# A change to a kernel

A Trainium2 kernel in raw Bass. Each change is traced through the code before it is run; then its result is given, and at the end why.

## The inputs

From the reference program:

~~~python
kernel_name = 'mk_adaln_d2_jaxref_r8_c3ef0d'
~~~

The reference program's inputs, by name, type and shape:

~~~text
L0_attn_x: float32 [8, 512, 128]
L0_attn_Wqkv: float32 [128, 384]
L0_attn_bqkv: float32 [384]
L0_attn_Wout: float32 [128, 128]
L0_attn_bout: float32 [128]
L0_ffn_w_gate: float32 [352, 128]
L0_ffn_w_up: float32 [352, 128]
L0_ffn_w_down: float32 [128, 352]
L0_c: float32 [8, 128]
L0_wmod: float32 [128, 768]
L1_attn_w_qkv: float32 [384, 128]
L1_attn_b_qkv: float32 [384]
L1_attn_w1_write: float32 [64, 128]
L1_attn_w2_write: float32 [64, 128]
L1_attn_w1_read: float32 [64, 128]
L1_attn_w2_read: float32 [64, 128]
L1_attn_w_out: float32 [128, 128]
L1_attn_b_out: float32 [128]
L1_attn_decay_logits: float32 [16]
L1_attn_bias_scale: float32 [16]
L1_ffn_w1_w: float32 [512, 128]
L1_ffn_w1_s: float32 [512]
L1_ffn_w2_w: float32 [512, 128]
L1_ffn_w2_s: float32 [512]
L1_ffn_h1_w: float32 [512, 512]
L1_ffn_h1_s: float32 [512]
L1_ffn_h2_w: float32 [512, 512]
L1_ffn_h2_s: float32 [512]
L1_ffn_w3_w: float32 [128, 512]
L1_ffn_w3_s: float32 [128]
L1_c: float32 [8, 128]
L1_wmod: float32 [128, 768]
~~~

## The kernel

This version passes the check below. Parts that the changes do not touch are left out, as marked.

~~~python
from contextlib import ExitStack
import concourse.bass as bass
import numpy as np
from concourse import mybir
F32 = mybir.dt.float32
F16 = mybir.dt.float16
BF16 = mybir.dt.bfloat16
I32 = mybir.dt.int32
ACT = mybir.ActivationFunctionType
ALU = mybir.AluOpType
AX = mybir.AxisListType
P = 128
B, T, D = 8, 512, 128
NT = T // P
FF = 352
HID = 512
NO = HID // P
H, DH = 16, 8
NL = 6
# ... lines 20 to 24 left out
def tiles(ap, n=NT):
    return ap.rearrange("p (t c) -> p t c", t=n)
def over(ap, n):
    return ap.rearrange("p (o c) -> p o c", o=1).to_broadcast([ap.shape[0], n, ap.shape[1]])
def each(ap, n):
    return ap.rearrange("p (c o) -> p c o", o=1).to_broadcast([ap.shape[0], ap.shape[1], n])
# ... lines 31 to 33 left out
class Chip:
    def __init__(self, nc, ctx):
        self.nc, self.ctx = nc, ctx
        self.pe, self.dve, self.act, self.pool, self.sp = nc.tensor, nc.vector, nc.scalar, nc.gpsimd, nc.sync
# ... lines 38 to 40 left out
    def sb(self, name, cols, dt=F32, rows=P, at=None):
        return (at or self.ctx).enter_context(self.nc.sbuf_tensor(name, [rows, cols], dt))[:, :]
    def banks(self, i, n):
        return self.psum[:, i * 512:(i + n) * 512]
    def signals(self, stage, names, at=None):
        return [(at or self.ctx).enter_context(self.nc.semaphore(f"{stage}_{n}")) for n in names.split()]
# ... lines 47 to 57 left out
        sb = c.sb
        self.X = sb("X", B * T)
        self.ident, self.identh, self.maskh, self.neghalf = sb("ident", P), sb("identh", P, BF16), sb("maskh", P, BF16), sb("neghalf", P)
        self.chan = {n: sb(n, B) for n in ("ca0", "sa0", "ca1", "sa1", "cb1", "sb1")}
        self.rows = {2: sb("rows2", B * len(GROUPS[2]) * D)}
# ... lines 63 to 70 left out
def norm_dve(dve, sh, b, xh, sig, free=()):
# ... lines 72 to 104 left out
def prepare(c, t, sh):
    pe, dve, act, pool, sp, bank = c.pe, c.dve, c.act, c.pool, c.sp, c.bank
    own = ExitStack()
    with own:
# ... lines 109 to 112 left out
        sb = lambda *a, **k: c.sb(*a, at=own, **k)
# ... lines 114 to 126 left out
        parts, mid = (sb(n, len(order) * D, dt=BF16, rows=W3) for n in ("parts", "mid"))
        pick = sb("pick", B, dt=BF16, rows=W3)
        part = lambda n: full[:, order.index(n) * D:(order.index(n) + 1) * D]
# ... lines 130 to 240 left out
def attention0(c, t, sh):
    pe, dve, act, pool, sp, bank = c.pe, c.dve, c.act, c.pool, c.sp, c.bank
    own = ExitStack()
    with own:
        sb = lambda *a, **k: c.sb(*a, at=own, **k)
# ... lines 246 to 252 left out
        s_pv, s_out, s_rsum, s_proj, s_Y, s_add, s_bias = c.signals("1", "pv out rsum proj Y add bias", own)
# ... lines 254 to 259 left out
        psA, psS, psP, psO, psY = bank[0:2], bank[2:4], bank[4:6], bank[6], bank[7]
# ... lines 261 to 455 left out
def quantise_dve(dve, src, n, tmps, s_step, k, before=(), before_tmps=()):
    amax, scale, inv, u, w = (x[:, 0:m] for x, m in zip(tmps, (n, n, n, n * 16, n * 16)))
# ... lines 458 to 460 left out
    dve.tensor_reduce(amax, tiles(src, n), AX.X, ALU.max, apply_absolute_value=True).then_inc(s_step, 1)
# ... lines 462 to 488 left out
def quantise_pool(pool, dst, n, tmps, s_step, k, s_out, before=()):
    scale, u = tmps[1][:, 0:n], tmps[3][:, 0:n * 16]
# ... lines 491 to 494 left out
def ffn0(c, t, sh):
    pe, dve, act, pool, sp, bank = c.pe, c.dve, c.act, c.pool, c.sp, c.bank
    own = ExitStack()
    with own:
        sb = lambda *a, **k: c.sb(*a, at=own, **k)
        FP = 3 * P
        HALVES = 2 * B
        s_w, s_pad = c.signals("2", "w pad")
        s_wstep, s_wq, s_wturn, s_wT = c.signals("2", "wstep wq wturn wT")
# ... lines 504 to 521 left out
        half = lambda x: h_[x // 2 % 2][:, x % 2 * 2 * FF:(x % 2 + 1) * 2 * FF]
# ... lines 523 to 538 left out
        def rows_dve(b):
# ... lines 540 to 551 left out
            dve.tensor_scalar(sh.ve, tiles(sh.mv)[:, :, 1], EPS, None, ALU.add).then_inc(s_ve, 1)
# ... lines 553 to 562 left out
        def rows_pool(b):
# ... lines 564 to 575 left out
            pool.tensor_tensor(tiles(m), tiles(xh), over(sh.row("cb0", b), NT), ALU.mult).then_inc(s_hm, 1)
            pool.wait_ge(s_hm, 2 * b + 1)
            pool.tensor_tensor(tiles(m), tiles(m), over(sh.row("sb0", b), NT), ALU.add).then_inc(s_hm, 1)
# ... lines 579 to 597 left out
        def hidden_act(b):
# ... lines 599 to 602 left out
            act.activation(xqT, psT, ACT.Copy).then_inc(s_xqT, 1)
# ... lines 604 to 635 left out
        def on_pe():
            def weights_pe():
                for k, n in enumerate(names):
                    yield from blank(9)
                    pe.wait_ge(s_wq, k + 1)
# ... lines 641 to 676 left out
        def on_act():
            def weights_act():
                for k, n in enumerate(names):
                    yield from blank(10)
                    act.wait_ge(s_wturn, k + 1)
                    act.activation(wT[n], psH[k % 2][:, 0:FP], ACT.Copy).then_inc(s_wT, 1)
                    yield
            def keep_tile(x, i):
# ... lines 685 to 687 left out
                act.activation(hqT[i], psH[i][:, 0:FP], ACT.Copy).then_inc(s_kept, 1)
# ... lines 689 to 701 left out
        def on_dve():
            def residual(b):
# ... lines 704 to 706 left out
                dve.tensor_tensor(tiles(Y), tiles(psY), over(sh.row("gb0", b), NT), ALU.mult).then_inc(s_Y, 1)
# ... lines 708 to 725 left out
        def on_pool():
            first(rows_pool, hidden_pool, weights_pool)
            for x in range(HALVES + 1):
# ... lines 729 to 739 left out
                if x < HALVES:
# ... lines 741 to 747 left out
def attention1(c, t, sh):
    nc, pe, dve, act, pool, sp, bank = c.nc, c.pe, c.dve, c.act, c.pool, c.sp, c.bank
    own = ExitStack()
    with own:
        sb = lambda *a, **k: c.sb(*a, at=own, **k)
        SCALE = float(DH) ** -0.5
# ... lines 754 to 764 stand in the diff
        SEG = NT + NP
        MAX_UNIT = 2.0 ** 15
# ... lines 767 to 772 stand in the diff
        s_LT, s_raw, s_dec32, s_rawlo, s_d16, s_dlo = c.signals("3", "LT raw dec32 rawlo d16 dlo")
        s_wstd, s_wline = c.signals("3", "wstd wline")
        s_fetch = c.signals("3", "fetch0 fetch1 fetch2 fetch3")
        s_inc, s_wq, s_own, s_ra, s_off, s_rb, s_rc, s_mx = c.signals("3", "inc wq own ra off rb rc mx")
        s_split, s_mT, s_mrow = c.signals("3", "split mT mrow")
        s_mset = c.signals("3", "mset0 mset1")
# ... lines 779 to 806 stand in the diff
        mrow = [sb(f"mrow{i}", P, dt=F16, rows=3 * G * NT) for i in range(2)]
        mleft, ident16 = sb("mleft", G * NT), sb("ident16", P, dt=F16)
        oS, O, oT = (sb(n, T) for n in ("oS", "O", "3oT"))
        Y = oT
        rs = sb("rs", 4 * NT)
        lg, bs = sb("lg", H), sb("bs", H)
        lgc, bsc = sb("lgc", 1, rows=NR), sb("bsc", 1, rows=NR)
        psD, psX, psDT, psXT, psO, psA = bank[0], c.banks(1, 2), bank[3], c.banks(4, 2), bank[6], bank[7]
        psM = psXT[0:3 * G * NT, NP * P:(NP + 1) * P]
# ... lines 816 to 827 stand in the diff
            return next((b for b in range(B) if rows_slot(b) + after == n), None)
        def sides(make):
            begun = {b: make(b) for b in range(1, B)}
            def go(n):
                for b in begun:
                    if n >= H * (b - 1) - AHEAD:
                        step(begun[b])
            for n in range(-AHEAD, 0):
                go(n)
            return go
        def on_sp():
            for dst, src in ((wqkv, t["wqkv1"]), (bqk, t["bqk1"]), (wl, t["wl"])):
                sp.dma_start(dst, src).then_inc(s_w, 16)
            for dst, src in ((lg, t["lg"].partition_broadcast(P)), (lgc, t["lgc"]), (bs, t["bs"].partition_broadcast(P)), (bsc, t["bsc"]), (wo, t["wo1"])):
                sp.dma_start(dst, src).then_inc(s_wb, 16)
            def blocks(n, p, r0, r1):
                return scr[n][p][r0:r1].rearrange("r h t -> (r h) t")
            def keep_std(b):
                p = b % 2
                sp.wait_ge(s_std, 2 * b + 2)
                if b >= 2:
# ... lines 849 to 855 stand in the diff
                    sp.dma_start(blocks("a", p, 0, 2 * DH)[:, off[a]:off[a + 1]].rearrange("(k p) t -> p k t", k=2), s4[:, 2:4, 0:P * a]).then_inc(s_wstd, 16)
                    sp.dma_start(blocks("a", p, 2 * DH, 3 * DH)[:, off[a]:off[a + 1]], s4[:, 2, 0:P * a]).then_inc(s_wstd, 16)
            def keep_lines(b):
# ... lines 859 to 878 stand in the diff
                sp.dma_start(QO[g % RING][R_LINES:R_MAX, :], mrow[g % 2]).then_inc(s_mset[g % 2], 16)
            sp.wait_ge(s_zero, 1 + 4 * RING)
            for i in range(RING):
                sp.dma_start(KB[i][R_LINES:R_MAX, :], units).then_inc(s_ones, 16)
                for x in range(2):
# ... lines 884 to 890 stand in the diff
            fetch(1)
            keep_std(1)
            for g in range(GROUPS_):
# ... lines 894 to 902 stand in the diff
            yield from blank(3)
            pe.wait_ge(s_xh, b + 1)
# ... lines 905 to 945 left out
        def operands_dve(b):
# ... lines 947 to 957 left out
            dve.tensor_scalar(nmean, tiles(sh.mv)[:, :, 0], -1.0, None, ALU.mult)
            dve.tensor_scalar(sh.ve, tiles(sh.mv)[:, :, 1], EPS, None, ALU.add).then_inc(s_ve, 1)
            yield from blank(10)
            dve.wait_ge(s_sq, b + 1)
            dve.tensor_reduce(n2.rearrange("p (s h) -> p s h", s=8), sq.rearrange("p (s i h) -> p s h i", s=8, i=NL), AX.X, ALU.add).then_inc(s_n2, 1)
# ... lines 963 to 967 left out
            for j in range(2):
                ps, hi, lo = psA[0:NR, :], part(raw, 2 - 2 * j), part(raw, 3 - 2 * j)
                dve.wait_ge(s_raw, 2 * b + j + 1)
                if j == 0:
# ... lines 972 to 980 stand in the diff
        def operands_act(b):
            yield from blank(3)
# ... lines 983 to 985 left out
            for i in range(NT):
                a_ = act.activation(xh[:, i * D:(i + 1) * D], sh.x(b)[:, i * D:(i + 1) * D], ACT.Identity, bias=shift[:, i:i + 1], scale=sh.rstd[:, i:i + 1])
            a_.then_inc(s_xh, 1)
# ... lines 989 to 992 left out
            act.activation(hT[:, 1:T + 1], psA, ACT.Identity, bias=sh.chan["sa1"][:, b:b + 1], scale=sh.chan["ca1"][:, b:b + 1]).then_inc(s_hT, 1)
            yield
            for j in range(2):
                act.wait_ge(s_qkmm, 2 * b + j + 1)
                if j == 0 and b:
                    act.wait_ge(s_L, b)
# ... lines 999 to 1007 stand in the diff
                act.wait_ge(s_line, 2 * b + s + 1)
                if s == 0 and b:
                    act.wait_ge(s_mult, 2 * b)
                    act.wait_ge(s_dlo, 2 * b)
                act.activation(part(cp, s), psA, ACT.Copy).then_inc(s_cp, 1)
                yield
            yield from blank(6)
# ... lines 1015 to 1025 stand in the diff
            pool.wait_ge(s_ve, b + 1)
            if b:
                pool.wait_ge(s_xh, b)
# ... lines 1029 to 1032 left out
            for j in range(2):
# ... lines 1034 to 1036 left out
                pool.tensor_copy(part(std, 2 * j), x32[j]).then_inc(s_hi, 1)
                pool.wait_ge(s_hi, 2 * b + j + 1)
                pool.tensor_tensor(part(std, 2 * j + 1), x32[j], part(std, 2 * j), ALU.subtract).then_inc(s_std, 1)
                yield
            yield from blank(2)
            points = cp.rearrange("p (t f c h) -> p t f c h", t=NT, f=4, c=4)
            Mv = M.rearrange("p (s w i h) -> p s w i h", s=8, w=2, i=NL)
# ... lines 1044 to 1046 left out
            for j in range(2):
                p1, p2 = points[:, :, 2 * j], points[:, :, 2 * j + 1]
                for x, i0 in ((0, 0), (1, 3), (2, 5)):
                    n = 3 - x
                    one = lambda q: q[:, :, x:x + 1, :].to_broadcast([P, NT, n, H])
                    to = Mv[:, NT * j:NT * (j + 1), :, i0:i0 + n, :]
# ... lines 1053 to 1063 left out
            pool.tensor_tensor(Lv[:, r, 2], Mv[:, r, 1, 3], Mv[:, r, 0, 3], ALU.subtract)
            pool.tensor_tensor(Lv[:, r, 3], Mv[:, r, 1, 2], Mv[:, r, 0, 2], ALU.subtract).then_inc(s_L, 1)
            pool.wait_ge(s_L, b + 1)
            if b:
                pool.wait_ge(s_d16, 2 * b)
# ... lines 1069 to 1071 left out
            for i in range(3):
                for k, (x_, y_) in enumerate(((rn, rn), (nh, n2))):
# ... lines 1074 to 1078 left out
                pool.wait_ge(s_newton, 12 * b + 4 * i + 4)
                if i < 2:
                    yield
# ... lines 1082 to 1090 stand in the diff
                i, h = place(n)
                return x[i][:, h * T + a * P:h * T + (a + 1) * P]
            def decayed(n, k, a):
                i, h = place(n)
                at = h * KX + off[a] + k * P
                return KA[i][:, at:at + P]
            def incidences(n):
                if n % G == 0:
                    pe.wait_ge(s_fetch[n // G % RING], 64 * (n // H + 1))
# ... lines 1100 to 1113 stand in the diff
                for x, (k, a) in enumerate(BY_ROW):
                    m = pe.matmul(psX[:, x * P:(x + 1) * P], block(QO, n, a), decayed(n, k, a), start=True, stop=True, skip_group_check=True)
                m.then_inc(s_off, 1)
            def incidences_by_key(n):
# ... lines 1118 to 1131 stand in the diff
                if n:
                    pe.wait_ge(s_expo, n)
                for x, (k, a) in enumerate(PAIRS):
                    m = pe.matmul(psXT[:, x * P:(x + 1) * P], decayed(n, k, a), block(QO, n, a), start=True, stop=True, skip_group_check=True)
                m.then_inc(s_offT, 1)
            def turn_maxima(g):
                pe.wait_ge(s_split, 5 * (g + 1))
                if g:
                    pe.wait_ge(s_mrow, g)
                pe.matmul(psM, m16[g % 2], ident16, start=True, stop=True).then_inc(s_mT, 1)
            def values(q, k):
                b = q // 4
                if k == 0:
                    pe.wait_ge(s_expd, G * (q + 1))
                    pe.wait_ge(s_expo, G * (q + 1))
                    if q:
                        pe.wait_ge(s_O, q)
                at, first = k * P, NT + sum(NT - 1 - x for x in range(k))
                for c0, c1, e0 in ((at, at + P, at), (at + P, T, first * P)):
                    if c0 < c1:
# ... lines 1152 to 1158 stand in the diff
            def turn_out(q):
                pe.wait_ge(s_oS, q + 1)
                for i in range(NT):
                    m = pe.transpose(psO[:, i * P:(i + 1) * P], oS[:, i * P:(i + 1) * P], sh.ident)
# ... lines 1163 to 1177 left out
                    m = pe.matmul(psA[:, i * D:(i + 1) * D], oT[:, i * P:(i + 1) * P], wo, start=True, stop=True)
                m.then_inc(s_proj, 1)
            pe.wait_ge(s_w, 48)
            pe.wait_ge(s_wb, 80)
# ... lines 1182 to 1217 stand in the diff
                if b is not None:
                    turn_rows(b)
                b = rows_at(n, 1)
# ... lines 1221 to 1235 stand in the diff
                dve.tensor_reduce(tiles(mo[g % 2][:, x * NT * NT:(x + 1) * NT * NT])[:, :, 0], tiles(psD), AX.X, ALU.max).then_inc(s_ra, 1)
            def largest_below(n):
                g, x = divmod(n, G)
                to = tiles(mo[g % 2][:, x * NT * NT:(x + 1) * NT * NT])
                dve.wait_ge(s_off, n + 1)
                dve.tensor_reduce(to[:, 2:4, 1:3], psX[:, 0:T].rearrange("p (a k c) -> p a k c", a=2, k=2), AX.X, ALU.max).then_inc(s_rb, 1)
                dve.tensor_reduce(mo[g % 2][:, x * NT * NT + 5:x * NT * NT + 16:10], tiles(psX[:, T:NP * P], 2), AX.X, ALU.max).then_inc(s_rc, 1)
                if x == G - 1:
                    dve.wait_ge(s_rc, n + 1)
                    if g >= 2:
                        dve.wait_ge(s_split, 5 * (g - 1))
                    dve.tensor_reduce(mx[g % 2], tiles(mo[g % 2], G * NT), AX.X, ALU.max).then_inc(s_mx, 1)
            def normalise(q):
                g4 = q % 4
                pv = psO.rearrange("p (i j e) -> p i j e", i=NT, j=4)
                rv = rs.rearrange("p (i j o) -> p i j o", i=NT, j=4)
                dve.wait_ge(s_oT, q + 1)
                dve.reciprocal(rv, pv[:, :, :, DH:DH + 1]).then_inc(s_rcp, 1)
                dve.wait_ge(s_rcp, q + 1)
                if g4 == 0 and q:
                    dve.wait_ge(s_OT, q // 4)
                dve.tensor_tensor(O.rearrange("p (i j e) -> p i j e", i=NT, j=H)[:, :, 4 * g4:4 * g4 + 4, :],
                                  pv[:, :, :, 0:DH], rv.to_broadcast([P, NT, 4, DH]), ALU.mult).then_inc(s_O, 1)
            def residual(b):
# ... lines 1260 to 1262 left out
                dve.tensor_tensor(tiles(Y), tiles(psA), over(sh.row("ga1", b), NT), ALU.mult).then_inc(s_Y, 1)
            dve.memset(units, MAX_UNIT).then_inc(s_zero, 1)
            for i in range(RING):
                for x in (QO, KB, KC, KA):
                    dve.memset(x[i].bitcast(I32), 0).then_inc(s_zero, 1)
            dve.wait_ge(s_sig, 1)
# ... lines 1269 to 1276 stand in the diff
            dve.tensor_scalar(bqk[:, 0:1], bqk[:, 0:1], SCALE, None, ALU.mult)
            dve.tensor_copy(ident16, sh.ident)
# ... lines 1279 to 1318 stand in the diff
                act.wait_ge(s_offT, n + 1)
                if n >= NE:
                    act.wait_ge(s_pv, (n - NE) // G + 1)
# ... lines 1322 to 1328 stand in the diff
                    act.wait_ge(s_mset[g % 2], 16 * (g // 2))
                act.activation(mrow[g % 2], psM, ACT.Copy).then_inc(s_mrow, 1)
            def gather(q):
                act.wait_ge(s_pv, q + 1)
                if q:
                    act.wait_ge(s_oT, q)
                act.activation(oS, psO, ACT.Copy).then_inc(s_oS, 1)
            def keep_rows(b):
# ... lines 1337 to 1339 left out
                act.activation(oT, psA, ACT.Copy).then_inc(s_rows, 1)
            act.wait_ge(s_wb, 80)
            act.activation(lg, lg, ACT.Sigmoid)
            act.activation(lgc, lgc, ACT.Sigmoid).then_inc(s_sig, 1)
            act.wait_ge(s_clamp, 1)
            act.activation(lg, lg, ACT.Ln)
            act.activation(lgc, lgc, ACT.Ln).then_inc(s_ln, 1)
            act.wait_ge(s_ln, 1)
# ... lines 1348 to 1373 stand in the diff
                done = 5 * g
                pool.wait_ge(s_mx, g + 1)
                if g >= 2:
                    pool.wait_ge(s_mT, g - 1)
                pool.tensor_scalar(mleft, mx[g % 2], -1.0 / MAX_UNIT, None, ALU.mult).then_inc(s_split, 1)
                pool.wait_ge(s_split, done + 1)
                pool.tensor_copy(parts[0], mleft).then_inc(s_split, 1)
                pool.wait_ge(s_split, done + 2)
                pool.tensor_tensor(mleft, mleft, parts[0], ALU.subtract).then_inc(s_split, 1)
                pool.wait_ge(s_split, done + 3)
                pool.tensor_copy(parts[1], mleft).then_inc(s_split, 1)
                pool.wait_ge(s_split, done + 4)
                pool.tensor_tensor(parts[2], mleft, parts[1], ALU.subtract).then_inc(s_split, 1)
            flag = dict(allow_small_or_imprecise_dtypes=True)
            pool.iota(Dq, pattern=[[1, P]], base=0, channel_multiplier=0, **flag)
            pool.iota(Dk, pattern=[[-1, KX // 2]], base=KX // 2, channel_multiplier=0, **flag)
            for x in past:
                g_ = pool.memset(x, 1.0)
            g_.then_inc(s_past, 1)
            pool.iota(D0[1], pattern=[[1, P]], base=0, channel_multiplier=-1, **flag)
# ... lines 1394 to 1410 stand in the diff
                    pool.wait_ge(s_bias, b + 1)
                    pool.tensor_tensor(sh.x(b), sh.x(b), Y, ALU.add).then_inc(s_add, 1)
# ... lines 1413 to 1418 left out
def ffn1(c, t, sh, out):
    pe, dve, act, pool, sp, bank = c.pe, c.dve, c.act, c.pool, c.sp, c.bank
    own = ExitStack()
    with own:
        sb = lambda *a, **k: c.sb(*a, at=own, **k)
        s_w, s_wa = c.signals("4", "w wa")
        s_whi, s_wlo, s_wmax, s_some, s_any, s_flag, s_seen = c.signals("4", "whi wlo wmax some any flag seen")
        norm = c.signals("4", "stats aggr ve rstd xh")
        s_stats, s_aggr, s_ve, s_rstd, s_xh = norm
        s_xT, s_h32, s_hhi, s_hlo = c.signals("4", "xT h32 hhi hlo")
        s_gate, s_up, s_sil, s_gated, s_hid, s_gelu, s_hi, s_lo = c.signals("4", "gate up sil gated hid gelu hi lo")
        s_proj, s_Y, s_add, s_store = c.signals("4", "proj Y add store")
        width = {"w1": HID, "w2": HID, "h1": NO * HID, "h2": NO * HID, "w3": NO * D}
# ... lines 1432 to 1439 left out
        Y = sb("4Y", T)
        psT, psY, ps = bank[0], bank[1], bank[2:8]
# ... lines 1442 to 1460 left out
        def on_sp():
            for n in ("w1", "w2"):
                sp.dma_start(w32[n], t[n]).then_inc(s_w, 16)
            for n in ("h1", "w3"):
                sp.dma_start(tiles(w32[n]), t[n].rearrange("(k p) o -> p k o", p=P)).then_inc(s_w, 16)
            for n in sc:
                sp.dma_start(sc[n], t[n]).then_inc(s_w, 16)
            for b in range(B):
                sp.wait_ge(s_add, b + 1)
                sp.dma_start(out[b:b + 1].rearrange("o (t p) c -> p (o t) c", p=P), tiles(sh.x(b))).then_inc(s_store, 16)
# ... lines 1471 to 1480 left out
        def normed_dve(b):
# ... lines 1482 to 1488 left out
            dve.tensor_tensor(hT[p][1], h32[p], hT[p][0], ALU.subtract).then_inc(s_hlo, 1)
            yield
        def normed_act(b):
# ... lines 1492 to 1496 left out
            act.activation(hT[p][0], h32[p], ACT.Copy).then_inc(s_hhi, 1)
# ... lines 1498 to 1502 left out
        def on_pe():
# ... lines 1504 to 1521 left out
            def rows(x, k, at=0, n=T):
                return [y[:, k * T + at:k * T + at + n] for y in x]
            for pair in range(B // 2):
                side = both(normed_pe, pair + 1)
                for s in range(2):
                    b = 2 * pair + s
                    for o in range(NO):
# ... lines 1529 to 1532 left out
                        passes(ps[bank_of(pair, k)], [(column(wt["w1"], 0, o), hT[s])]).then_inc(s_gate, 1)
                        emptied(pe, pair, k + 1)
                        passes(ps[bank_of(pair, k + 1)], [(column(wt["w2"], 0, o), hT[s])]).then_inc(s_up, 1)
                        step(side)
                for l, w in enumerate(("h1", "h2")):
                    for s in range(2):
                        for o in range(NO):
# ... lines 1540 to 1543 left out
                            passes(ps[bank_of(pair, k)], [(column(wt[w], j, o), rows(act_[s][l], j)) for j in range(NO)]).then_inc(s_hid, 1)
# ... lines 1545 to 1555 left out
        def on_act():
            act.dma_start(tiles(w32["h2"]), t["h2"].rearrange("(k p) o -> p k o", p=P)).then_inc(s_wa, 16)
# ... lines 1558 to 1560 left out
            for n, i in pieces:
                act.activation(wt[n][0][:, i:i + HID], w32[n][:, i:i + HID], ACT.Copy).then_inc(s_whi, 1)
                step(side, 2)
            step(side, 24)
            def split(pair, layer, s, o):
                f = split_of(pair, layer, s, o)
                act.wait_ge(s_gated, 8 * pair + 4 * s + o + 1) if layer == 0 else act.wait_ge(s_gelu, 16 * pair + 8 * (layer - 1) + 4 * s + o + 1)
                act.activation(act_[s][layer % 2][0][:, o * T:(o + 1) * T], f32_[f % 3], ACT.Copy).then_inc(s_hi, 1)
            for pair in range(B // 2):
                side = both(normed_act, pair + 1)
                for s in range(2):
                    for o in range(NO):
# ... lines 1573 to 1576 left out
                        act.activation(g_[(8 * pair + n) % 3], ps[bank_of(pair, 2 * n)], ACT.Silu, scale=sc["w1s"][:, o:o + 1]).then_inc(s_sil, 1)
# ... lines 1578 to 1581 left out
                for l, scale in enumerate(("h1s", "h2s")):
                    for s in range(2):
                        for o in range(NO):
# ... lines 1585 to 1587 left out
                            act.activation(f32_[f % 3], ps[bank_of(pair, 16 + n)], ACT.Gelu, scale=sc[scale][:, o:o + 1]).then_inc(s_gelu, 1)
# ... lines 1589 to 1591 left out
        def on_dve():
            side = both(normed_dve, 0)
            for j, (n, i) in enumerate(pieces):
                hi, lo, full = (x[:, i:i + HID] for x in (*wt[n], w32[n]))
                dve.wait_ge(s_whi, j + 1)
                dve.tensor_tensor(lo, full, hi, ALU.subtract).then_inc(s_wlo, 1)
# ... lines 1598 to 1606 left out
            dve.tensor_scalar(flag, any_, 0.0, None, ALU.is_gt).then_inc(s_flag, 1)
            def split(pair, layer, s, o):
# ... lines 1609 to 1611 left out
                dve.tensor_tensor(lo, f32_[f % 3], hi, ALU.subtract).then_inc(s_lo, 1)
            for pair in range(B // 2):
                side = both(normed_dve, pair + 1)
                for s in range(2):
                    for o in range(NO):
# ... lines 1617 to 1623 left out
                        dve.scalar_tensor_tensor(f32_[f % 3], ps[bank_of(pair, 2 * n + 1)], sc["w2s"][:, o:o + 1], g_[(8 * pair + n) % 3], ALU.mult, ALU.mult).then_inc(s_gated, 1)
# ... lines 1625 to 1631 left out
                for s in range(2):
# ... lines 1633 to 1636 left out
                    dve.tensor_tensor(tiles(Y), tiles(psY), over(sh.row("gb1", b), NT), ALU.mult).then_inc(s_Y, 1)
# ... lines 1638 to 1697 left out
~~~

## The check

Each version is built for the chip and then run in the instruction-level simulator with its race detector on. The run must end, and the outputs must be finite and agree with the reference within bounds. A version can fail by a data race, a semaphore race, a deadlock, NaN or inf, wrong values, a read of memory that it has not written, or a refusal by the build. The simulator fills memory that was never written with NaN and refuses most reads of bytes that still belong to an earlier tile. The race detector takes semaphore waits and drains, with what follows from them, as order. Queue order serves between TensorE's matmuls and transposes, except in the row-tile case below; on another engine it does not order a compute instruction's write after an earlier compute instruction's read, whatever the distance. It also counts as data races, when nothing orders them, two engines on one PSUM bank and 32-partition quadrant, reads included; two matmuls from different row tiles of one tiling mode into one bank and quadrant; and two Pool instructions in which different Q7 cores both read or both write the same 16 partitions, the cores being counted from each operand's start partition. A wait on an engine's compute instruction covers its earlier compute instructions. Most reads of SBUF or PSUM bytes last written under another tensor's name are refused, padding included.

## Change 1, to the kernel above

~~~diff
--- before.py
+++ after.py
@@ -754,11 +754,13 @@
         NR, KX = NL * H, T * (NT - 1) // 2
         VH = DH + 1
         NP4 = 4 * 4 * H
-        HEADS, G, RING, LAG = B * H, 4, 4, 8
+        HEADS, G, RING, LAG, NV = B * H, 4, 4, 8, 3
         GROUPS_ = HEADS // G
         LAST = HEADS + LAG + 4 * G
-        R_STD, R_DEC, R_LINES = 3 * DH, 3 * DH + 3 * NL, 3 * DH + 6 * NL
+        R_NEAR = 3 * NL
+        R_STD, R_DEC, R_LINES = R_NEAR + 3 * DH, R_NEAR + 3 * DH + 3 * NL, R_NEAR + 3 * DH + 6 * NL
         R_MAX = R_LINES + 3
+        HB = P // 2
         PAIRS = [(k, a) for k in range(NT) for a in range(k + 1, NT)]
         BY_ROW = [(0, 2), (1, 2), (0, 3), (1, 3), (0, 1), (2, 3)]
         NP = len(PAIRS)
@@ -767,6 +769,7 @@
         off = [P * a * (a - 1) // 2 for a in range(NT + 1)]
         s_w, s_wb, s_edge = c.signals("3", "w wb edge")
         s_iota, s_sig, s_clamp, s_ln, s_dk, s_dec, s_zero, s_ones, s_W, s_Wm, s_past = c.signals("3", "iota sig clamp ln dk dec zero ones W Wm past")
+        s_arg, s_half, s_mask = c.signals("3", "arg half mask")
         s_stats, s_aggr, s_ve, s_rstd, s_shift, s_xh = c.signals("3", "stats aggr ve rstd shift xh")
         s_xT, s_hT, s_qkmm, s_x32, s_hi, s_std = c.signals("3", "xT hT qkmm x32 hi std")
         s_vmm, s_vv, s_line, s_cp, s_mult, s_L, s_sq, s_n2, s_rn, s_newton, s_Ln = c.signals("3", "vmm vv line cp mult L sq n2 rn newton Ln")
@@ -779,28 +782,33 @@
         s_incT, s_wk, s_ownT, s_offT, s_expd, s_expo = c.signals("3", "incT wk ownT offT expd expo")
         s_pv, s_oS, s_oT, s_rcp, s_O, s_OT, s_rows, s_proj, s_Y, s_add, s_bias = c.signals("3", "pv oS oT rcp O OT rows proj Y add bias")
         scr = {n: nc.dram_tensor(f"scr_{n}", [2, r, H, w], F16, kind="Internal").ap()
-               for n, r, w in (("q", R_MAX, T), ("k", R_STD + 3 * NL, T), ("a", R_DEC, KX))}
+               for n, r, w in (("q", R_MAX, T), ("k", R_STD + 3 * NL, T), ("a", R_DEC - R_NEAR, KX))}
         hT, xh = sb("3hT", T + 1), sb("3xh", T)
         std = sb("std", 4 * T, dt=F16)
         raw = sb("raw", 4 * T, dt=F16, rows=NR)
         dq, dk = sb("dq", 2 * T, dt=F16, rows=NR), sb("dk", 2 * KX, dt=F16, rows=NR)
-        vv = [sb(f"vv{i}", NT * H * VH + 32) for i in range(3)]
+        dqn, dkn = sb("dqn", T, dt=F16, rows=NR), sb("dkn", T, dt=F16, rows=NR)
+        vv = [sb(f"vv{i}", NT * H * VH + 32) for i in range(NV)]
         M, L, sq, cp = sb("M", 8 * 2 * NR), sb("L", 8 * NR), sb("sq", 8 * NR), sb("cp", NT * NP4)
         x32 = [M[:, i * T:(i + 1) * T] for i in range(2)]
         dk32, dq32 = sq[0:NR, 0:KX], cp[0:NR, 0:T]
+        dqn32, dkn32 = cp[0:NR, T:T + NT * HB], cp[0:NR, T + NT * HB:T + 2 * NT * HB]
         n2, rn, nh = (sb(n, 8 * H) for n in ("n2", "rn", "nh"))
         wqkv, wl, wo, bqk = sb("3wqkv", 3 * D), sb("wl", NP4), sb("3wo", D), sb("3bqk", 2)
         nmean, shift = sb("3nmean", NT), sb("3shift", NT)
-        W, WT = sb("W", H * P), sb("WT", H * P)
+        W, WT = sb("W", H * HB), sb("WT", H * HB)
+        maskq, maskk = sb("maskq", P, dt=BF16), sb("maskk", HB, dt=BF16)
         Dq, Dk = sb("Dq", P, rows=NR), sb("Dk", KX // 2, rows=NR)
         QO = [sb(f"QO{i}", G * T, dt=F16) for i in range(RING)]
         KB = [sb(f"KB{i}", G * T, dt=F16) for i in range(RING)]
         KC = [sb(f"KC{i}", G * T, dt=F16) for i in range(RING)]
         KA = [sb(f"KA{i}", G * KX, dt=F16) for i in range(RING)]
-        ET = [sb(f"ET{i}", SEG * P) for i in range(7)]
+        ET = [sb(f"ET{i}", SEG * P) for i in range(8)]
         NE = len(ET)
         units = ET[0][0:3, 0:G * T // 2].bitcast(F16)
-        D0, past = ([ET[x][:, i * P:(i + 1) * P] for i in range(2)] for x in (1, 2))
+        D0, past = ([ET[x][:, T + i * P:T + (i + 1) * P] for i in range(2)] for x in (1, 2))
+        D0h, pasth = ([ET[x][:, T + 2 * P + i * HB:T + 2 * P + (i + 1) * HB] for i in range(2)] for x in (1, 2))
+        cut = ET[3][:, T:T + HB].bitcast(BF16)
         mo = [sb(f"mo{i}", G * NT * NT) for i in range(2)]
         mx = [sb(f"mx{i}", G * NT) for i in range(2)]
         m16 = [sb(f"m16{i}", 3 * G * NT, dt=F16) for i in range(2)]
@@ -816,12 +824,14 @@
         part = lambda x, i, w=T: x[:, i * w:(i + 1) * w]
         rows_of = lambda x, n: x.rearrange("p (k t) -> p k t", k=n)
         hnow = lambda i: hT[:, 1 + i * P:1 + (i + 1) * P]
+        half = lambda x, i: tiles(x)[:, :, i * HB:(i + 1) * HB]
+        HALVES = (slice(0, HB), slice(HB, P))
         def place(n):
             return n // G % RING, n % G
         def group_at(n, after):
             q, r = divmod(n - after - G - LAG, G)
             return q if r == 0 and 0 <= q < GROUPS_ else None
-        AHEAD = 10
+        AHEAD = 11
         def rows_slot(b):
             return H * b + 31
         def rows_at(n, after):
@@ -849,7 +859,7 @@
                     for i in range(RING):
                         sp.wait_ge(s_fetch[i], 64 * (b - 1))
                 s4 = rows_of(std, 4)
-                for n, k0, twice in (("q", 0, (DH, 0)), ("k", 2, (0, 2 * DH))):
+                for n, k0, twice in (("q", 0, (R_NEAR + DH, R_NEAR)), ("k", 2, (R_NEAR, R_NEAR + 2 * DH))):
                     sp.dma_start(blocks(n, p, twice[0], twice[0] + 2 * DH).rearrange("(k p) t -> p k t", k=2), s4[:, k0:k0 + 2, :]).then_inc(s_wstd, 16)
                     sp.dma_start(blocks(n, p, twice[1], twice[1] + DH), part(std, k0)).then_inc(s_wstd, 16)
                 for a in range(1, NT):
@@ -859,20 +869,23 @@
                 p = b % 2
                 sp.wait_ge(s_dlo, 2 * b + 2)
                 sp.wait_ge(s_rawlo, 2 * b + 2)
-                for n, r0, x, first_twice in (("a", R_STD, rows_of(dk, 2), False), ("k", R_STD, rows_of(raw, 4)[:, 2:4], False),
+                for n, r0, x, first_twice in (("a", 3 * DH, rows_of(dk, 2), False), ("k", R_STD, rows_of(raw, 4)[:, 2:4], False),
                                               ("q", R_STD, rows_of(dq, 2), True), ("q", R_DEC, rows_of(raw, 4)[:, 0:2], True)):
                     two, one = (r0 + NL, r0) if first_twice else (r0, r0 + 2 * NL)
                     sp.dma_start(blocks(n, p, two, two + 2 * NL).rearrange("(k p) t -> p k t", k=2), x).then_inc(s_wline, 16)
                     sp.dma_start(blocks(n, p, one, one + NL), x[:, 0, :]).then_inc(s_wline, 16)
+                for n, x, z, parts in (("k", dkn, 0, (0, 1, 0)), ("q", dqn, 1, (0, 0, 1))):
+                    for i, hilo in enumerate(parts):
+                        sp.dma_start(half(blocks(n, p, NL * i, NL * (i + 1)), z), tiles(part(x, hilo, T // 2))).then_inc(s_wline, 16)
             def fetch(g):
                 i, b = g % RING, g // RING
                 if g % RING == 0:
                     sp.wait_ge(s_wstd, 160 * (b + 1))
-                    sp.wait_ge(s_wline, 128 * (b + 1))
+                    sp.wait_ge(s_wline, 224 * (b + 1))
                 if g >= RING:
                     sp.wait_ge(s_ownT, G * (g - RING + 1))
                     sp.wait_ge(s_offT, G * (g - RING + 1))
-                for dst, r0, n, k0, k1 in ((QO, 0, "q", 0, R_MAX), (KC, R_DEC, "k", R_STD, R_DEC), (KB, 0, "k", 0, R_STD), (KA, 0, "a", 0, R_DEC)):
+                for dst, r0, n, k0, k1 in ((QO, 0, "q", 0, R_MAX), (KC, R_DEC, "k", R_STD, R_DEC), (KB, 0, "k", 0, R_STD), (KA, R_NEAR, "a", 0, R_DEC - R_NEAR)):
                     sp.dma_start(dst[i][r0:r0 + k1 - k0, :].rearrange("p (h t) -> p h t", h=G), scr[n][b % 2][k0:k1, G * i:G * (i + 1), :]).then_inc(s_fetch[i], 16)
             def set_maxima(g):
                 sp.wait_ge(s_mrow, g + 1)
@@ -884,7 +897,10 @@
                     sp.dma_start(KA[i][R_LINES:R_MAX, x * G * KX // 2:(x + 1) * G * KX // 2], units[:, 0:G * KX // 2]).then_inc(s_ones, 16)
                 for p in range(2):
                     sp.dma_start(scr["q"][p][R_LINES:R_MAX, G * i:G * (i + 1), :], KC[0][0:3, :].rearrange("p (h t) -> p h t", h=G)).then_inc(s_ones, 16)
-            sp.wait_ge(s_ones, 5 * RING * 16)
+            for n in ("q", "k"):
+                for p in range(2):
+                    sp.dma_start(scr[n][p][0:R_NEAR].rearrange("r (g h) t -> (r g) (h t)", g=H // G), KC[0][0:R_NEAR * H // G, :]).then_inc(s_ones, 16)
+            sp.wait_ge(s_ones, 5 * RING * 16 + 64)
             keep_std(0)
             keep_lines(0)
             fetch(0)
@@ -894,9 +910,9 @@
                 b, x = divmod(g, RING)
                 if x == 2 and b + 1 < B:
                     keep_lines(b + 1)
-                set_maxima(g)
                 if g + 2 < GROUPS_:
                     fetch(g + 2)
+                set_maxima(g)
                 if x == 2 and b + 2 < B:
                     keep_std(b + 2)
         def operands_pe(b):
@@ -972,9 +988,11 @@
                     if b:
                         dve.wait_ge(s_dlo, 2 * b)
                     for a in range(1, NT):
-                        v = dve.tensor_tensor(dk32[:, off[a]:off[a + 1]], ps[:, 0:P * a], Dk[:, KX // 2 - P * a:], ALU.mult)
+                        dve.tensor_tensor(dk32[:, off[a]:off[a + 1]], ps[:, 0:P * a], Dk[:, KX // 2 - P * a:], ALU.mult)
+                    v = dve.tensor_tensor(tiles(dkn32), half(ps, 0), over(Dk[:, KX // 2 - HB:], NT), ALU.mult)
                 else:
-                    v = dve.tensor_tensor(tiles(dq32), tiles(ps), over(Dq, NT), ALU.mult)
+                    dve.tensor_tensor(tiles(dq32), tiles(ps), over(Dq, NT), ALU.mult)
+                    v = dve.tensor_tensor(tiles(dqn32), half(ps, 1), over(Dq[:, 0:HB], NT), ALU.mult)
                 v.then_inc(s_dec32, 1)
                 dve.tensor_tensor(lo, ps, hi, ALU.subtract).then_inc(s_rawlo, 1)
                 yield from blank(2)
@@ -999,9 +1017,9 @@
                 act.activation(x32[j], psA, ACT.Identity, bias=bqk[:, j:j + 1], scale=SCALE if j == 0 else 1.0).then_inc(s_x32, 1)
                 yield
             act.wait_ge(s_vmm, b + 1)
-            if b >= 3:
-                act.wait_ge(s_pv, 4 * (b - 2))
-            act.activation(vv[b % 3][:, 0:NT * H * VH].rearrange("p (i h e) -> p i h e", i=NT, h=H)[:, :, :, 0:DH],
+            if b >= NV:
+                act.wait_ge(s_pv, 4 * (b - NV + 1))
+            act.activation(vv[b % NV][:, 0:NT * H * VH].rearrange("p (i h e) -> p i h e", i=NT, h=H)[:, :, :, 0:DH],
                            psA.rearrange("p (i h e) -> p i h e", i=NT, h=H), ACT.Copy).then_inc(s_vv, 1)
             yield
             for s in range(2):
@@ -1015,11 +1033,12 @@
             for j in range(2):
                 act.wait_ge(s_LT, 2 * b + j + 1)
                 if j == 0 and b:
-                    act.wait_ge(s_wline, 128 * b)
+                    act.wait_ge(s_wline, 224 * b)
                 act.activation(part(raw, 2 - 2 * j), psA[0:NR, :], ACT.Copy).then_inc(s_raw, 1)
                 yield
                 act.wait_ge(s_dec32, 2 * b + j + 1)
-                act.activation(part(dk, 0, KX) if j == 0 else part(dq, 0), dk32 if j == 0 else dq32, ACT.Copy).then_inc(s_d16, 1)
+                act.activation(part(dk, 0, KX) if j == 0 else part(dq, 0), dk32 if j == 0 else dq32, ACT.Copy)
+                act.activation(part(dkn if j == 0 else dqn, 0, T // 2), dkn32 if j == 0 else dqn32, ACT.Copy).then_inc(s_d16, 1)
                 yield
         def operands_pool(b):
             yield from blank(2)
@@ -1082,9 +1101,10 @@
             pool.tensor_tensor(Lv, Lv, rn.rearrange("p (s o h) -> p s o h", s=8, o=1).to_broadcast([P, 8, NL, H]), ALU.mult).then_inc(s_Ln, 1)
             yield from blank(3)
             for j in range(2):
-                width, x32_, x16 = (KX, dk32, dk) if j == 0 else (T, dq32, dq)
+                width, x32_, x16, near32, near = (KX, dk32, dk, dkn32, dkn) if j == 0 else (T, dq32, dq, dqn32, dqn)
                 pool.wait_ge(s_d16, 2 * b + j + 1)
-                pool.tensor_tensor(part(x16, 1, width), x32_, part(x16, 0, width), ALU.subtract).then_inc(s_dlo, 1)
+                pool.tensor_tensor(part(x16, 1, width), x32_, part(x16, 0, width), ALU.subtract)
+                pool.tensor_tensor(part(near, 1, T // 2), near32, part(near, 0, T // 2), ALU.subtract).then_inc(s_dlo, 1)
                 yield from blank(2)
         def on_pe():
             def block(x, n, a):
@@ -1100,14 +1120,16 @@
                 if n:
                     pe.wait_ge(s_ra, n)
                 for a in range(NT):
-                    m = pe.matmul(psD[:, a * P:(a + 1) * P], block(QO, n, a), block(KC, n, a), start=a == 0, stop=False, skip_group_check=True)
+                    for z in HALVES:
+                        m = pe.matmul(psD[z, a * P + HB:(a + 1) * P], block(QO, n, a)[:, z], block(KC, n, a)[:, z], start=a == 0, stop=False, skip_group_check=True)
                 m.then_inc(s_inc, 1)
             def on_diagonal(n):
                 pe.wait_ge(s_wq, n + 1)
                 for a in range(NT):
-                    pe.matmul(psD[:, a * P:(a + 1) * P], block(QO, n, a), block(KB, n, a), start=False, stop=False, skip_group_check=True)
-                    m = pe.matmul(psD[:, a * P:(a + 1) * P], sh.identh, sh.maskh, start=False, stop=True, skip_group_check=True)
-                m.then_inc(s_own, 1)
+                    q, k = block(QO, n, a), block(KB, n, a)
+                    pe.matmul(psD[HB:P, a * P:(a + 1) * P], q[:, HB:P], k, start=False, stop=False, skip_group_check=True)
+                    pe.matmul(psD[0:HB, a * P + HB:(a + 1) * P], q[:, 0:HB], k[:, 0:HB], start=False, stop=False, skip_group_check=True)
+                pe.matmul(tiles(psD), sh.identh, over(maskq, NT), start=False, stop=True, skip_group_check=True).then_inc(s_own, 1)
             def below(n):
                 if n:
                     pe.wait_ge(s_rc, n)
@@ -1118,14 +1140,16 @@
                 if n:
                     pe.wait_ge(s_expd, n)
                 for a in range(NT):
-                    m = pe.matmul(psDT[:, a * P:(a + 1) * P], block(KC, n, a), block(QO, n, a), start=a == 0, stop=False, skip_group_check=True)
+                    for z in HALVES:
+                        m = pe.matmul(psDT[z, a * P:a * P + HB], block(KC, n, a)[:, z], block(QO, n, a)[:, z], start=a == 0, stop=False, skip_group_check=True)
                 m.then_inc(s_incT, 1)
             def on_diagonal_by_key(n):
                 pe.wait_ge(s_wk, n + 1)
                 for a in range(NT):
-                    pe.matmul(psDT[:, a * P:(a + 1) * P], block(KB, n, a), block(QO, n, a), start=False, stop=False, skip_group_check=True)
-                    m = pe.matmul(psDT[:, a * P:(a + 1) * P], sh.maskh, sh.identh, start=False, stop=True, skip_group_check=True)
-                m.then_inc(s_ownT, 1)
+                    q, k = block(QO, n, a), block(KB, n, a)
+                    pe.matmul(psDT[0:HB, a * P:(a + 1) * P], k[:, 0:HB], q, start=False, stop=False, skip_group_check=True)
+                    pe.matmul(psDT[HB:P, a * P:a * P + HB], k[:, HB:P], q[:, HB:P], start=False, stop=False, skip_group_check=True)
+                pe.matmul(half(psDT, 0), sh.identh, over(maskk, NT), start=False, stop=True, skip_group_check=True).then_inc(s_ownT, 1)
             def below_by_key(n):
                 if n % G == 0:
                     pe.wait_ge(s_mset[n // G % 2], 16 * (n // G // 2 + 1))
@@ -1152,7 +1176,7 @@
                         for n in range(G * q, G * q + G):
                             h = n % H
                             r, v0 = 32 * (h % 4), (k * H + h) * VH
-                            m = pe.matmul(psO[r:r + 32, c0:c1], vv[b % 3][:, v0:v0 + 32], ET[n % NE][:, e0:e0 + c1 - c0],
+                            m = pe.matmul(psO[r:r + 32, c0:c1], vv[b % NV][:, v0:v0 + 32], ET[n % NE][:, e0:e0 + c1 - c0],
                                           start=c0 == 0, stop=k == NT - 1, skip_group_check=True)
                 if k == NT - 1:
                     m.then_inc(s_pv, 1)
@@ -1182,36 +1206,24 @@
             step(operands_pe(0), 30)
             pe.wait_ge(s_ones, 5 * RING * 16)
             pe.wait_ge(s_edge, 1)
+            pe.wait_ge(s_mask, 1)
             side = sides(operands_pe)
             incidences(0)
-            below(0)
             for n in range(LAST):
                 j = n - LAG
                 if n < HEADS:
                     on_diagonal(n)
-                if 0 <= j < HEADS:
-                    on_diagonal_by_key(j)
-                if 0 <= j + 1 < HEADS:
-                    below_by_key(j + 1)
-                if n >= 5 and (n - 5) % G == 0 and (n - 5) // G < GROUPS_:
-                    turn_maxima((n - 5) // G)
-                if n + 1 < HEADS:
-                    incidences(n + 1)
-                q = group_at(n, 0)
+                q = group_at(n, 1)
                 if q is not None:
                     values(q, 0)
-                q = group_at(n, 1)
+                q = group_at(n, 2)
                 if q is not None:
                     values(q, 1)
-                q = group_at(n, 2)
+                q = group_at(n, 3)
                 if q is not None:
                     values(q, 2)
                     values(q, 3)
-                if 0 <= j + 1 < HEADS:
-                    incidences_by_key(j + 1)
-                if n + 1 < HEADS:
-                    below(n + 1)
-                q = group_at(n, 3)
+                q = group_at(n, 4)
                 if q is not None:
                     turn_out(q)
                 b = rows_at(n, 0)
@@ -1221,15 +1233,28 @@
                 if b is not None:
                     project(b)
                 side(n)
+                if 0 <= j < HEADS:
+                    incidences_by_key(j)
+                if n < HEADS:
+                    below(n)
+                if n + 1 < HEADS:
+                    incidences(n + 1)
+                if 0 <= j < HEADS:
+                    on_diagonal_by_key(j)
+                if 0 <= j + 1 < HEADS:
+                    below_by_key(j + 1)
+                g, x = divmod(n - 5, G)
+                if x == 0 and 0 <= g < GROUPS_:
+                    turn_maxima(g)
         def on_dve():
             def weigh(n):
                 h = n % H
                 dve.wait_ge(s_inc, n + 1)
-                dve.tensor_tensor(tiles(psD), tiles(psD), over(W[:, h * P:(h + 1) * P], NT), ALU.mult).then_inc(s_wq, 1)
+                dve.tensor_tensor(half(psD, 1), half(psD, 1), over(W[:, h * HB:(h + 1) * HB], NT), ALU.mult).then_inc(s_wq, 1)
             def weigh_by_key(n):
                 h = n % H
                 dve.wait_ge(s_incT, n + 1)
-                dve.tensor_tensor(tiles(psDT), tiles(psDT), over(WT[:, h * P:(h + 1) * P], NT), ALU.mult).then_inc(s_wk, 1)
+                dve.tensor_tensor(half(psDT, 0), half(psDT, 0), over(WT[:, h * HB:(h + 1) * HB], NT), ALU.mult).then_inc(s_wk, 1)
             def largest_on_diagonal(n):
                 g, x = divmod(n, G)
                 dve.wait_ge(s_own, n + 1)
@@ -1269,8 +1294,9 @@
             dve.wait_ge(s_iota, 1)
             for x in (lg, lgc):
                 dve.tensor_scalar(x, x, 2.0 ** -60, None, ALU.max)
-            for x in D0:
-                v = dve.tensor_scalar(x, x, 0.0, None, ALU.max)
+            for x, to in zip(D0, D0h):
+                for z in HALVES:
+                    v = dve.tensor_scalar(to[z, :], x[z, z], 0.0, None, ALU.max)
             v.then_inc(s_clamp, 1)
             dve.memset(hT[:, 0:1], 0.0)
             dve.wait_ge(s_w, 48)
@@ -1279,40 +1305,56 @@
             for x in mo:
                 dve.memset(x, -3e38)
             for x in vv:
-                v = dve.memset(x, 1.0)
+                dve.memset(x, 1.0)
+            for x in ET:
+                v = dve.memset(half(x[HB:P, 0:T], 0), 0.0)
             v.then_inc(s_edge, 1)
+            dve.wait_ge(s_ln, 1)
+            dve.wait_ge(s_clamp, 1)
+            for w, d in zip((W, WT), D0h):
+                dve.tensor_tensor(tiles(w, H), over(d, H), each(lg, HB), ALU.mult).then_inc(s_arg, 1)
             dve.wait_ge(s_edge, 1)
             side = operands_dve(0)
             step(side, 2)
             dve.wait_ge(s_dk, 1)
             dve.tensor_scalar(Dq, Dq, bsc, None, ALU.mult).then_inc(s_dec, 1)
-            dve.wait_ge(s_past, 2)
+            dve.wait_ge(s_past, 3)
+            for x in HALVES:
+                for y, to in zip(past, pasth):
+                    v = dve.tensor_copy(to[x, :], y[x, x])
+            v.then_inc(s_half, 1)
+            dve.memset(maskq[0:HB, 0:HB], -1e30)
+            dve.memset(maskq[HB:P, 0:HB], 0.0)
+            for x in HALVES:
+                dve.tensor_copy(maskq[x, HB:P], sh.maskh[x, x])
+                v = dve.tensor_copy(maskk[x, :], cut[x, x])
+            v.then_inc(s_mask, 1)
+            dve.wait_ge(s_half, 1)
             for i, w in enumerate((W, WT)):
                 dve.wait_ge(s_W, i + 1)
-                for h in range(H):
-                    x = w[:, h * P:(h + 1) * P]
-                    v = dve.scalar_tensor_tensor(x, x, bs[:, h:h + 1], past[i], ALU.mult, ALU.mult)
-            v.then_inc(s_Wm, 1)
+                dve.tensor_tensor(tiles(w, H), tiles(w, H), each(bs, HB), ALU.mult).then_inc(s_Wm, 1)
+                dve.wait_ge(s_Wm, 2 * i + 1)
+                dve.tensor_tensor(tiles(w, H), tiles(w, H), over(pasth[i], H), ALU.mult).then_inc(s_Wm, 1)
             dve.wait_ge(s_dec, 1)
             step(side, 30)
-            dve.wait_ge(s_Wm, 1)
+            dve.wait_ge(s_Wm, 4)
             side = sides(operands_dve)
             for n in range(LAST):
                 j = n - LAG
                 if n < HEADS:
                     weigh(n)
+                if 0 < n <= HEADS:
+                    largest_below(n - 1)
+                if n < HEADS:
+                    largest_on_diagonal(n)
                 if 0 <= j < HEADS:
                     weigh_by_key(j)
-                if n < HEADS:
-                    largest_on_diagonal(n)
-                q = group_at(n, 4)
+                q = group_at(n, 5)
                 if q is not None:
                     normalise(q)
                 b = rows_at(n, 2)
                 if b is not None:
                     residual(b)
-                if n < HEADS:
-                    largest_below(n)
                 side(n)
         def on_act():
             def below(n):
@@ -1322,7 +1364,9 @@
                 act.activation(ET[n % NE][:, T:SEG * P], psXT[:, 0:NP * P], ACT.Exp).then_inc(s_expo, 1)
             def on_diagonal(n):
                 act.wait_ge(s_ownT, n + 1)
-                act.activation(ET[n % NE][:, 0:T], psDT, ACT.Exp).then_inc(s_expd, 1)
+                to = ET[n % NE][:, 0:T]
+                act.activation(to[0:HB, :], psDT[0:HB, :], ACT.Exp)
+                act.activation(half(to[HB:P, :], 1), half(psDT[HB:P, :], 0), ACT.Exp).then_inc(s_expd, 1)
             def keep_maxima(g):
                 act.wait_ge(s_mT, g + 1)
                 if g >= 2:
@@ -1348,26 +1392,27 @@
             act.activation(Dq, Dq, ACT.Exp, scale=lgc)
             act.activation(Dk, Dk, ACT.Exp, scale=lgc).then_inc(s_dk, 1)
             for i, w in enumerate((W, WT)):
-                for h in range(H):
-                    a_ = act.activation(w[:, h * P:(h + 1) * P], D0[i], ACT.Exp, scale=lg[:, h:h + 1])
-                a_.then_inc(s_W, 1)
+                act.wait_ge(s_arg, i + 1)
+                act.activation(w, w, ACT.Exp).then_inc(s_W, 1)
             act.wait_ge(s_edge, 1)
             step(operands_act(0), 30)
             side = sides(operands_act)
             for n in range(LAST):
                 j = n - LAG
                 side(n)
-                q = group_at(n, 3)
+                q = group_at(n, 4)
                 if q is not None:
                     gather(q)
                 b = rows_at(n, 1)
                 if b is not None:
                     keep_rows(b)
                 if 0 <= j < HEADS:
-                    below(j)
                     on_diagonal(j)
-                if n >= 5 and (n - 5) % G == 0 and (n - 5) // G < GROUPS_:
-                    keep_maxima((n - 5) // G)
+                g, x = divmod(n - 5, G)
+                if x == 0 and 0 <= g < GROUPS_:
+                    keep_maxima(g)
+                if 0 <= j + 1 < HEADS:
+                    below(j + 1)
         def on_pool():
             def maxima(g):
                 parts = [part(m16[g % 2], k, G * NT) for k in range(3)]
@@ -1394,17 +1439,20 @@
             pool.iota(D0[0], pattern=[[-1, P]], base=0, channel_multiplier=1, **flag).then_inc(s_iota, 1)
             pool.wait_ge(s_past, 1)
             pool.affine_select(out=past[0], in_=past[0], compare_op=ALU.is_gt, fill=0.0, base=0, pattern=[[-1, P]], channel_multiplier=1)
-            pool.affine_select(out=past[1], in_=past[1], compare_op=ALU.is_gt, fill=0.0, base=0, pattern=[[1, P]], channel_multiplier=-1).then_inc(s_past, 1)
+            pool.affine_select(out=past[1], in_=past[1], compare_op=ALU.is_gt, fill=0.0, base=0, pattern=[[1, P]], channel_multiplier=-1)
+            pool.memset(cut, 0.0).then_inc(s_past, 1)
+            pool.wait_ge(s_past, 2)
+            pool.affine_select(out=cut, in_=cut, compare_op=ALU.is_ge, fill=-1e30, base=0, pattern=[[1, P]], channel_multiplier=-1).then_inc(s_past, 1)
             step(operands_pool(0), 30)
             side = sides(operands_pool)
             for n in range(LAST):
-                if n and n % G == 0 and n // G - 1 < GROUPS_:
-                    maxima(n // G - 1)
                 b, x = divmod(n, H)
                 if x == 0 and b < B:
                     pool.wait_ge(s_xh, b + 1)
                     pool.tensor_tensor(tiles(sh.x(b)), tiles(sh.x(b)), over(sh.row("bg1", b), NT), ALU.add).then_inc(s_bias, 1)
                 side(n)
+                if n and n % G == 0 and n // G - 1 < GROUPS_:
+                    maxima(n // G - 1)
                 b = rows_at(n, 2)
                 if b is not None:
                     pool.wait_ge(s_Y, b + 1)
~~~

### Trace

1. Hunks in order.
 - Constants: NV=3, R_NEAR=18, R_STD=42, R_DEC=60, R_LINES=78, R_MAX=81, HB=64.
 - Semaphores arg, half, mask.
 - Scratch "a" gets R_DEC-R_NEAR=42 rows; new dqn, dkn, dqn32, dkn32, maskq, maskk, D0h, pasth, cut; W and WT halve; ET goes to 8 tiles.
 - Helper `half`, HALVES; AHEAD=11.
 - keep_std row offsets; keep_lines has six more DMAs (224); fetch ranges; zeroing DMAs on s_ones; fetch before set_maxima.
 - operands_dve, operands_act and operands_pool make the near factors.
 - PE diagonal matmuls by 64-row halves in psD and psDT, mask matmuls; PE loop reordered.
 - DVE halves, W built from D0h, ET zero memsets, reordered loop; ACT exp by halves, below(j+1); Pool cut, maxima later.

2. Row map. QO takes "q" 0..81: near 0..18, std 18..42, decay 42..60, lines 60..78, maxima 78..81. KB takes "k" 0..42. KC takes "k" 42..60 at rows 60..78. KA takes "a" 0..42 at rows 18..60, whose decay part is rows 24..42 of the scratch, so KA 42..60. Each meets the matching rows of QO, and the rest are memset zeros. The pairs for q are (hi, hi, lo) and for k (hi, lo, hi). This closes.

3. Near rows. `half(blocks(n, p, NL * i, NL * (i + 1)), z)` is [96, 4, 64] and the source is `tiles(part(x, hilo, T // 2))`, also [96, 4, 64]. Six DMAs add 96: 128+96=224, as waited. The other half of each block in scratch is written by four DMAs from `KC[0][0:72, :]`, [72, 2048], after `sp.wait_ge(s_zero, 1 + 4 * RING)`. SP waits 320+64=384 before fetch(0), so the bytes exist before they are read. This closes.

4. s_ones on PE. The kept line is `pe.wait_ge(s_ones, 5 * RING * 16)`, that is 320, while 24 DMAs now post 384. Could the wait pass with a KB unit row still missing? Yes as a count: the last four DMAs may supply part of the count while earlier ones are in flight, because by the Trainium skill's DMA page completion is not FIFO per issuing engine. The data stays safe: incidences(0) waits `s_fetch[n // G % RING]`, and fetch(0) is issued only after SP saw 384. What is left is a wait that different increments could meet. It is a real suspicion for a semaphore race; whether the detector takes one queue's DMAs as an ordered stream is not settled by the printed lines.

5. psD bits. For a=0, `start=a==0` on `psD[z, ...]` clears the bank in the quadrants of z only; both z do it once, before any other write of that half. The Trainium skill's PSUM page gives the zero region as bank × quadrants written. DVE scales half 1 without touching bits. on_diagonal adds there; in rows 64..127, columns 0..63 the bit is clear and the write overwrites. Rows 0..63, columns 0..63 are written by the mask matmul with -1e30. So the reduce over `tiles(psD)` meets only written data. All operands begin at row 0 with K=128, hence one row tile; outputs start at 0 or 64. This closes.

6. psDT. Keys 0..63 fill all 128 queries; keys 64..127 fill columns 0..63 with queries 64..127. maskk comes from cut, kept where query ≥ key. ACT reads `psDT[0:HB, :]` and `half(psDT[HB:P, :], 0)`, both written. The ET part it skips (rows 64.., half 0) is memset to zero in all eight tiles and never overwritten: below writes T onward, and the scratch views D0, past, D0h, pasth and cut all start at T or beyond. units uses rows 0..2. This closes.

7. ET reuse with 8 tiles. below(8) on ACT at n=15 waits s_pv ≥ 1. PE runs values(0, 2) and values(0, 3) when `group_at(n, 3)` gives 0: 15-3-12=0, the same n=15, before its own below_by_key(8). No cycle there. fetch(g+2) before set_maxima(g): it wants ownT ≥ 4(g-1), heads of group g-2, whose maxima were sent two trips earlier. This closes.

8. First trips of the main loop. n=0: PE on_diagonal(0) needs wq 1 from weigh(0), which has inc 1 from before the loop. DVE largest_below(0) runs at n=1 and needs off 1, posted by PE below(0) at n=0. n=8: j=0; PE incidences_by_key(0) comes late in trip 8; DVE weigh_by_key(0) is after largest_on_diagonal(8), whose own 9 is posted by PE on_diagonal(8) at the trip's start. Nothing in PE's trip before incidences_by_key needs DVE's later work. Fine.

9. n=16. PE: on_diagonal(16), then turn_out(0) (`group_at(16, 4)`: 16-4-12=0), waiting s_oS 1 from gather(0), which ACT runs at its n=16 after s_pv 1. Of PE, ACT's earlier trips need only the earlier trips. Fine.

10. n=17, PE. on_diagonal(17) is issued, then `q = group_at(n, 1)`: 17-1-12=4, so q=1 and values(1, 0) runs. It contains `if q: pe.wait_ge(s_O, q)`, so PE waits s_O ≥ 1. After it in program order comes `incidences_by_key(j)` with j=9, the one that raises s_incT to 10.

11. n=17, DVE. weigh(17) has inc 18 from PE trip 16; largest_below(16) has off 17; largest_on_diagonal(17) gets own 18. Then `weigh_by_key(j)` with j=9 waits `dve.wait_ge(s_incT, n + 1)`, which is 10. Only after it comes `q = group_at(n, 5)`: 17-5-12=0, normalise(0), the first increment of s_O.

12. Could s_incT already be 10, or s_O already 1? incidences_by_key has one printed call, in the loop; its trips 8..16 served heads 0..8, giving 9. The call before the loop is only `incidences(0)`. normalise is called once, at group_at(n, 5), never before 17. So PE waits for s_O, posted after DVE's weigh_by_key(9); DVE waits for s_incT, posted after PE's values(1, 0). Both queues are in order, so the circle holds.

13. The former order as a comparison. values(1, 0) and normalise(0) both stood at n=16, and DVE's weigh_by_key(8) needed incT 9, which PE had issued at n=15 as `incidences_by_key(j + 1)`. The rewrite moved incidences_by_key to its own trip and behind values, removing that lead. The side generators offer no escape, since each queue is stopped inside its own trip.

14. Remaining places. W: s_arg 1 and 2 precede each exp, s_Wm 1 and 3 the second multiplication of each table; mask and half waits match. dkn32 and dqn32 take cp columns 512..1024 of NP4*4=1024, in bounds. The V ring NV=3 is the former number. No further fault appears.

15. Weighing. The s_ones wait of step 4 comes earlier in time, but it is possible rather than certain, and its data is protected. The circle at n=17 is met on every schedule and rests entirely on printed lines. The forecast is that the run stops with PE in values(1, 0) and DVE in weigh_by_key(9), with a semaphore race as the lesser alternative.

Verdict before the run: it deadlocks (chance of passing: 3 in 100).

### Result

The version failed with a semaphore race.

~~~text
SemaphoreRace: PE (I-3656) waits for semaphore $184 3_ones >= 320, which can be met by SP (I-3087) (incremented it to 16), SP (I-3088) (incremented it to 32), SP (I-3089) (incremented it to 48), SP (I-3090) (incremented it to 64), SP (I-3091) (incremented it to 80), SP (I-3092) (incremented it to 96), SP (I-3093) (incremented it to 112), SP (I-3094) (incremented it to 128), SP (I-3095) (incremented it to 144), SP (I-3096) (incremented it to 160), SP (I-3097) (incremented it to 176), SP (I-3098) (incremented it to 192), SP (I-3099) (incremented it to 208), SP (I-3100) (incremented it to 224), SP (I-3101) (incremented it to 240), SP (I-3102) (incremented it to 256), SP (I-3103) (incremented it to 272), SP (I-3104) (incremented it to 288), SP (I-3105) (incremented it to 304), SP (I-3106) (incremented it to 320) and also by SP (I-3091) (incremented it to 80), SP (I-3092) (incremented it to 9
~~~

## Trying a fix

Step 4 names it: PE I-3656 waits for 3_ones >= 320, while 24 SP DMAs post 384; the message is cut, but two sets can meet 320. Await 384. Steps 10 to 12 add a later circle, so weigh_by_key(j) moves behind normalise, residual and side(n).

~~~diff
--- before.py
+++ after.py
@@ -1205,5 +1205,5 @@
             pe.wait_ge(s_wb, 80)
             step(operands_pe(0), 30)
-            pe.wait_ge(s_ones, 5 * RING * 16)
+            pe.wait_ge(s_ones, 5 * RING * 16 + 64)
             pe.wait_ge(s_edge, 1)
             pe.wait_ge(s_mask, 1)
@@ -1348,6 +1348,4 @@
                 if n < HEADS:
                     largest_on_diagonal(n)
-                if 0 <= j < HEADS:
-                    weigh_by_key(j)
                 q = group_at(n, 5)
                 if q is not None:
@@ -1357,4 +1355,6 @@
                     residual(b)
                 side(n)
+                if 0 <= j < HEADS:
+                    weigh_by_key(j)
         def on_act():
             def below(n):
~~~

Only the full set of 24 increments can meet 384. At n=17, normalise(0) then needs just PE's trip 16 and frees values(1, 0), after which incT reaches 10. The weighing now follows the same PE order, with side work before key work. The likely risks are left-out side generators, whose waits and psA turns shift with AHEAD=11, and a data race that the stopped run had not reached. Chance of passing: 68 in 100.

The patched version passed the check.

The run bears out both edits together; neither was tested alone, and the patched version was not run on a chip. Awaiting 384 cures the race, and `normalise(q)` ahead breaks the circle. Moving the weighing behind `residual` and `side(n)` as well was not shown to be needed, and gives up its earlier place. The forecast's "just PE's trip 16" holds for normalise's own `s_oT` wait, if the left-out end of `turn_out` raises that semaphore; `largest_on_diagonal(17)` before it needs PE's trip 17.

## Why change 1 failed

A wait for at least a count is a semaphore race when an increment that it does not count can help to meet it in place of a counted one and is ordered neither after the wait nor after the increments that it counts. Here SP issues all 24 DMAs with no wait between them, so the last four can help to meet 320 in place of earlier ones. The check lists a semaphore race as a failure, and the Trainium skill's DMA page gives the ground: DMAs in flight that share a semaphore may fill each other's count. Before the change 320 was the full total, so one set alone could meet it.

On a chip this race alone would likely do no harm (not run). PE's first use of those rows follows `pe.wait_ge(s_fetch[n // G % RING], 64 * (n // H + 1))`, and SP issues `fetch(0)` only after seeing 384.

The trace in hindsight. Step 4 had the counts right, then left the race open: whether one queue's DMAs count as an ordered stream was "not settled by the printed lines". It had itself noted that completion is not FIFO per issuing engine, and the check exempts no protected data. Step 15 then ranked the race below the hang as "possible rather than certain". The missing order is missing on every schedule, and the wait stands before PE's main loop, so it is met first. Step 2's "the rest are memset zeros" is false of rows 78 to 80 of KB and KA, which SP fills from `units`; the result does not turn on it.

The circle of steps 10 to 12 recounts correctly, but no run shows it, since the race was reported first. The patched version does not have it: it puts `normalise(q)` ahead of `weigh_by_key(j)`, and its pass fits that finding without proving it.

To carry over. When a change adds DMAs to an existing semaphore, compare every engine's wait on it with the new total; a partial count is a semaphore race if an added increment is ordered neither after the wait nor after the increments it counts, even where a later wait protects the data.
